# A change to a kernel

A Trainium2 kernel in raw Bass. Each change is traced through the code before it is run; then its result is given, and at the end why.

## The inputs

From the reference program:

~~~python
kernel_name = 'mk_flamingo_gated_d2_seqx_r8_3b70f5'
~~~

The reference program's inputs, by name, type and shape:

~~~text
x: float32 [32, 128, 128]
ctx_1024: float32 [32, 128, 128]
g_xattn: float32 [2]
g_ffn: float32 [2]
L0_xattn_ifgate_w: float32 [16, 384]
L0_xattn_ifgate_b: float32 [16]
L0_xattn_outnorm_w: float32 [128]
L0_ffn_W1: float32 [512, 128]
L0_ffn_b1: float32 [512]
L0_ffn_W2: float32 [128, 512]
L0_ffn_b2: float32 [128]
L1_ffn_gate_weight: float32 [8, 128]
L1_ffn_w1: float32 [8, 512, 128]
L1_ffn_b1: float32 [8, 512]
L1_ffn_w2: float32 [8, 128, 512]
L1_ffn_b2: float32 [8, 128]
~~~

## The kernel

This version passes the check below. Parts that the changes do not touch are left out, as marked.

~~~python
from contextlib import ExitStack
import concourse.bass as bass
import concourse.mybir as mybir
F32 = mybir.dt.float32
BF16 = mybir.dt.bfloat16
I32 = mybir.dt.int32
ALU = mybir.AluOpType
ACT = mybir.ActivationFunctionType
AX = mybir.AxisListType.X
P = 128
B = 32
D = 128
NH, DH = 8, 16
HID = 512
NC = HID // P
E = 8
G4 = B // 4
TOK = B * P
KTH = 4 * 128 * 6
MAGIC = 12582912.0
BIG = 1e30
LN_EPS, NORM_EPS, BACKEND_EPS = 1e-5, 1e-6, 5e-5
GATE_CAP = 15.0
VW = DH + 1
RC = 32
NRC = P // RC
RW = P + 1
def program(nc, x, ctx_, g_x, g_f, if_w, if_b, on_w, a_w1, a_b1, a_w2, a_b2, gate_w, m_w1, m_b1, m_w2, m_b2, out):
    with ExitStack() as stack:
        def sb(name, shape, dt=F32):
            return stack.enter_context(nc.sbuf_tensor(name, shape, dt))
        def sem(name):
            return stack.enter_context(nc.semaphore(name))
        def dram(name, shape, dt):
            return nc.dram_tensor(name, shape, dt)
        xs = sb("xs", [P, B, D])
# ... lines 37 to 39 left out
        A = sb("A", [P, 16384])
        Bm = sb("Bm", [P, 14848])
        slab = sb("slab", [P, 2048])
        slab2 = sb("slab2", [P, 512])
        PS = stack.enter_context(nc.psum_tensor("PS", [P, 8, 512], F32))
# ... lines 45 to 84 left out
        hf = A[:, 9216:11264].rearrange("p (s t) -> p s t", s=4)
        hh = A[:, 11264:13312].bitcast(BF16).rearrange("p (s c t) -> p s c t", s=2, c=NC)
        hl = A[:, 13312:15360].bitcast(BF16).rearrange("p (s c t) -> p s c t", s=2, c=NC)
# ... lines 88 to 91 left out
        identf = sb("identf", [P, P])
# ... lines 93 to 96 left out
        ones = sb("ones", [P, P])
# ... lines 98 to 111 left out
        tg = sb("tg", [P, 4])
# ... lines 113 to 116 left out
        b2blk = sb("b2blk", [32, 4, D])
        small_t = sb("small_t", [P, 92])
# ... lines 119 to 132 left out
        w2n = Bm[:, 13824:14336]
        wqb = Bm[:, 14336:14848].bitcast(BF16)
        w1q = slab2[:, 0:256].bitcast(BF16)
        w2q = slab2[:, 256:512].bitcast(BF16).rearrange("p (c d) -> p c d", c=NC)
        aa = sb("aa", [P, B])
        ee = sb("ee", [B, P + 4])
        rowm = sb("rowm", [B, P])
        pathm = Bm[:, 4096:8192].rearrange("p (b j) -> p b j", b=B)
        hmm = sb("hmm", [P, 2, B])
        selw = A[:, 16128:16256].bitcast(BF16)
        eT = sb("eT", [P, 2, B])
        aa_tmp = Bm[:, 10752:14848].rearrange("p (b d) -> p b d", b=B)
        wraw = slab[:, 0:1024].rearrange("p (s c) -> p s c", s=2)
        wcp = slab[:, 1024:2048].rearrange("p (s c) -> p s c", s=2)
        lg = A[:, 15360:15616].rearrange("p (b e) -> p b e", b=B)
        gts = A[:, 15616:15872].rearrange("p (b e) -> p b e", b=B)
        gtT = A[0:32, 15872:16128].rearrange("p (s t) -> p s t", s=2)
        sel = sb("sel", [P, 16])
        seli = sb("seli", [P, 8], I32)
        d_dram = dram("d_scratch", (B, P, P), F32).ap()
        r_dram = dram("r_scratch", (B, RW, RW), F32).ap()
        k_dram = dram("k_scratch", (B, P, P), BF16).ap()
        S = {n: sem(n) for n in (
            "pool_step", "dve_step", "act_step",
            "consts_made", "small_in", "b2_in", "small_turned", "small_kept", "tg_in_ready", "tg_ready",
            "csq_done", "bn_done", "ln_sqrt", "ln_done", "q_turned", "c_turned", "q_kept", "k_kept",
            "gates_summed", "gates_biased", "gates_capped", "nlf_ready", "cumsum_done", "a_ready", "a_turned",
            "m_ready", "m_turned", "m_tok_ready", "expnm_ready", "parts_ready", "mblk_ready", "vaug_ready",
            "kslot_ready", "qslot_ready", "ld_ready", "sc_ready", "exp_done", "prod_done", "av_done", "o_kept",
            "osq_done", "osum_done", "osqrt_done",
            "mm_ready", "mm_turned", "mm_global", "mm_spread", "scale_ready", "x_scaled", "xq_ready",
            "xq_turned", "xqT_kept", "aw_in", "w_scaled", "wq_ready", "wq_turned", "wq_kept",
            "ffn1_done", "gelu_done", "h_scaled", "hq_ready", "b2_added", "ffn2_done", "ffn2_added",
            "x3T_turned", "x3T_kept", "dsum_done", "dsq_ready", "dist_ready", "d_out", "row_done",
            "r_out", "r9_in", "left_ready", "k_made", "k_cut", "k_out", "k_in",
            "track_done", "e_turned", "e_kept", "path_ready", "expanded", "expanded_added",
            "raw_turned", "raw_kept", "w_split",
            "x4_turned", "x4_kept", "x4_split", "logits_done", "count_ready", "count_all", "gates_ready",
            "gt_turned", "gt_kept", "gb_done", "gb_added", "h_ready", "h_gelu", "h_high", "h_low_even", "h_low_odd", "y_ready",
            "y_added", "stored")}
        x_in = [sem(f"x_in{c}") for c in range(4)]
        ctx_in = [sem(f"ctx_in{c}") for c in range(4)]
        d_in = [sem(f"d_in{c}") for c in range(2)]
        raw_in = [sem(f"raw_in{c}") for c in range(2)]
        def bank(n, a=0, b=512):
            return PS[:, n, a:b]
        def bankb(n):
            return PS[:, n, 0:256].bitcast(BF16)
        def g4(ap, g):
            return ap[:, 4 * g:4 * g + 4]
        def four(ap):
            return ap.rearrange("p (k t) -> p k t", k=4)
        def rep(ap, n):
            return ap.unsqueeze(1).to_broadcast([ap.shape[0], n, ap.shape[1]])
        def last(ap, n):
            return ap.unsqueeze(2).to_broadcast([ap.shape[0], ap.shape[1], n])
        def raw_load(pool, n):
            if n < E:
                dst, src = four(wraw[:, n % 2, :]), m_w1[n].rearrange("(c p) d -> p c d", c=NC)
            else:
                dst, src = wraw[:, n % 2, :], m_w2[n - E]
            pool.dma_start(dst, src).then_inc(raw_in[n % 2], 16)
        def steps_out(sp, c):
            sp.wait_ge(S["k_cut"], c + 1)
            for q in range(4):
                sp.dma_start(k_dram[:, RC * c + 8 * q:RC * c + 8 * q + 8], ch_d[32 * q:32 * q + 32]).then_inc(S["k_out"], 16)
            sp.wait_ge(S["k_out"], 64 * (c + 1))
            sp.dma_start(kb[0:B, RC * c:RC * c + RC], k_dram[:, RC * c:RC * c + RC]).then_inc(S["k_in"], 16)
        def back_steps(dve, link, c):
            dve.wait_ge(S["r9_in"], 64 * (c + 1))
# ... lines 203 to 205 left out
            dve.tensor_tensor(ch_g, r9[:, 0:8, 0:P], r9[:, 0:8, 1:RW], ALU.is_le)
            dve.tensor_tensor(ch_m, r9[:, 1:9, 0:P], ch_m, ALU.is_ge).then_inc(S["left_ready"], 1)
            dve.wait_ge(S["k_made"], c + 1)
            fl = lambda v: v.rearrange("p r j -> p (r j)")
# ... lines 210 to 216 left out
        def _(sp):
            small = [(ifw_n, if_w), (ifb_b[:], if_b.partition_broadcast(P)),
                     (onw_b[:], on_w.partition_broadcast(P)),
                     (tgr[:, 0:2], g_x.partition_broadcast(P)), (tgr[:, 2:4], g_f.partition_broadcast(P)),
                     (ab1_n, a_b1.rearrange("(c p) -> c p", c=NC)), (ab2_b[:], a_b2.partition_broadcast(P)),
                     (gw_n, gate_w), (mb1_n, m_b1.rearrange("e (c p) -> (e c) p", c=NC))]
            for c in range(4):
                sp.dma_start(xs[:, 8 * c:8 * c + 8], x[8 * c:8 * c + 8].rearrange("b t d -> t b d")).then_inc(x_in[c], 16)
                sp.dma_start(cs[:, 8 * c:8 * c + 8], ctx_[8 * c:8 * c + 8].rearrange("b t d -> t b d")).then_inc(ctx_in[c], 16)
                if c == 0:
                    for dst, src in small:
                        sp.dma_start(dst, src).then_inc(S["small_in"], 16)
            sp.wait_ge(S["consts_made"], 1)
            for k in range(4):
                sp.dma_start(b2blk[8 * k:8 * k + 8, k, :], m_b2).then_inc(S["b2_in"], 16)
            sp.wait_ge(S["av_done"], 2 * B + 2)
            sp.dma_start(w1n.rearrange("p (c d) -> p c d", c=NC), a_w1.rearrange("(c p) d -> p c d", c=NC)).then_inc(S["aw_in"], 16)
            sp.dma_start(w2n, a_w2).then_inc(S["aw_in"], 16)
            for g in range(G4):
                sp.wait_ge(S["dist_ready"], g + 1)
                sp.dma_start(d_dram[4 * g:4 * g + 4].rearrange("b i j -> i b j"), g4(dist, g)).then_inc(S["d_out"], 16)
            sp.wait_ge(S["d_out"], 16 * G4)
            for c in range(2):
                sp.dma_start(dring[0:B, c], d_dram[:, RC * c:RC * c + RC]).then_inc(d_in[c], 16)
            for c in range(NRC):
                sp.wait_ge(S["row_done"], RC * (c + 1))
                lo = 0 if c == 0 else 1
                sp.dma_start(r_dram[:, RC * c + lo:RC * c + RC + 1], rring[0:B, c % 2, lo:RC + 1]).then_inc(S["r_out"], 16)
                if c + 2 < NRC:
                    sp.dma_start(dring[0:B, c % 2], d_dram[:, RC * (c + 2):RC * (c + 3)]).then_inc(d_in[c % 2], 16)
                sp.wait_ge(S["r_out"], 16 * (c + 1))
                if c >= 1:
                    sp.wait_ge(S["left_ready"], c)
                for q in range(4):
                    rows = r_dram[:, RC * c + 8 * q:RC * c + 8 * q + 9]
                    sp.dma_start(r9[32 * q:32 * q + 32], rows).then_inc(S["r9_in"], 16)
                if c >= 1:
                    steps_out(sp, c - 1)
            steps_out(sp, NRC - 1)
            with sp.Fori(0, G4) as blk:
                sp.wait_ge(S["y_added"], blk * E + (E + 2))
                sp.dma_start(out[bass.ds(blk * 4, 4)].rearrange("b t d -> t b d"),
                             xs[:, bass.ds(blk * 4, 4)]).then_inc(S["stored"], 16)
            sp.wait_ge(S["stored"], 16 * G4)
        @block.gpsimd
        def _(pool):
            steps = [0]
            def link(ins):
                steps[0] += 1
                ins.then_inc(S["pool_step"], 1)
                pool.wait_ge(S["pool_step"], steps[0])
            pool.sem_inc(S["h_low_even"], 2)
            pool.memset(identf[:], 0.0)
            pool.memset(identb[:], 0.0)
            pool.memset(tri[:], 1.0)
            pool.memset(neg[:], 0.0)
            pool.memset(ones[:], 1.0)
            pool.iota(pidx[:, 0:1], [[0, 1]], base=0, channel_multiplier=1)
            pool.iota(hidx[:], [[1, 8]], base=0, channel_multiplier=0)
            pool.iota(iota2[:], [[2, P]], base=0, channel_multiplier=0, allow_small_or_imprecise_dtypes=True)
            link(pool.memset(b2blk[:], 0.0))
            line = [[1, P]]
            pool.affine_select(out=identf[:], in_=identf[:], compare_op=ALU.not_equal, fill=1.0, base=0, pattern=line, channel_multiplier=-1)
            pool.affine_select(out=identb[:], in_=identb[:], compare_op=ALU.not_equal, fill=1.0, base=0, pattern=line, channel_multiplier=-1)
            pool.affine_select(out=tri[:], in_=tri[:], compare_op=ALU.is_ge, fill=0.0, base=0, pattern=line, channel_multiplier=-1)
            pool.affine_select(out=neg[:], in_=neg[:], compare_op=ALU.is_ge, fill=-BIG, base=0, pattern=line, channel_multiplier=-1).then_inc(S["consts_made"], 1)
            for c in range(4):
                pool.wait_ge(ctx_in[c], 16)
            v4 = vaug.rearrange("p b (h w) -> p (b h) w", h=NH)
            pool.memset(v4[:, :, DH:VW], 1.0)
            pool.tensor_scalar(v4[:, :, 0:DH], cs[:].rearrange("p b (h w) -> p (b h) w", h=NH), 1.0, 0.0, ALU.mult, ALU.add).then_inc(S["vaug_ready"], 1)
            pool.wait_ge(S["k_kept"], G4)
            with pool.Fori(0, G4) as g:
                for k in range(4):
                    pool.wait_ge(S["sc_ready"], g * 8 + (2 * k + 2))
                    pool.tensor_copy(kslot[:, k % 2, :], kT[:, bass.ds(g * 512 + k * P, P)]).then_inc(S["kslot_ready"], 1)
            pool.wait_ge(S["scale_ready"], 2)
            pool.tensor_tensor(xs[:], xs[:], rep(ab2_b[:], B), ALU.add).then_inc(S["b2_added"], 1)
            raw_load(pool, 0)
            raw_load(pool, 1)
            pool.wait_ge(S["dsum_done"], G4)
            for n in range(2 * E):
                wh, wl = (w1h, w1l) if n < E else (w2h, w2l)
                pool.wait_ge(S["raw_kept"], n + 1)
                if n + 2 < 2 * E:
                    raw_load(pool, n + 2)
                src = four(wcp[:, n % 2, :])
                link(pool.tensor_scalar(wh[:, n % E], src, 1.0, 0.0, ALU.mult, ALU.add))
                pool.tensor_tensor(wl[:, n % E], src, wh[:, n % E], ALU.subtract).then_inc(S["w_split"], 1)
            link(pool.memset(scanmask, 1.0))
            link(pool.memset(scanmask[:, :, 0:1], 0.0))
            for c in range(NRC):
                pool.wait_ge(S["left_ready"], c + 1)
                link(pool.tensor_tensor(ch_k, rep(iota2[:], 8), ch_g, ALU.subtract))
                pool.tensor_tensor(ch_k, ch_k, ch_m, ALU.mult).then_inc(S["k_made"], 1)
            with pool.Fori(0, G4) as blk:
                for e in range(E):
                    for c in range(0, NC, 2):
                        pool.wait_ge(S["h_high"], blk * (E * NC) + (e * NC + c + 1))
                        pool.tensor_tensor(hl[:, e % 2, c, :], hf[:, c, :], hh[:, e % 2, c, :], ALU.subtract).then_inc(S["h_low_even"], 1)
        @block.scalar
        def _(act):
            steps = [0]
            def link(ins):
                steps[0] += 1
                ins.then_inc(S["act_step"], 1)
                act.wait_ge(S["act_step"], steps[0])
            def ln(n):
                for h in range(2):
                    act.wait_ge(S["bn_done"], 2 * n + h + 1)
                    act.activation(lnt[:, 5, 16 * h:16 * h + 16], lnt[:, 4, 16 * h:16 * h + 16], ACT.Sqrt, bias=cst[:, 0:1]).then_inc(S["ln_sqrt"], 1)
            act.sem_inc(S["exp_done"], 2)
            act.sem_inc(S["o_kept"], 2)
            act.sem_inc(S["h_gelu"], 4)
            act.wait_ge(S["tg_in_ready"], 1)
            act.activation(tg[:], tgr[:], ACT.Tanh).then_inc(S["tg_ready"], 1)
            for c in range(4):
                act.wait_ge(ctx_in[c], 16)
            act.activation(aa_tmp, cs[:], ACT.Square).then_inc(S["csq_done"], 1)
            ln(0)
            for g in range(G4):
                act.wait_ge(S["c_turned"], g + 1)
                act.activation(kT[:, 512 * g:512 * g + 512], bank(2 + g % 2), ACT.Copy).then_inc(S["k_kept"], 1)
            act.wait_ge(S["gates_biased"], 1)
            act.activation(pre, pre, ACT.Tanh, scale=1.0 / GATE_CAP).then_inc(S["gates_capped"], 1)
            act.wait_ge(S["gates_capped"], 1)
            link(act.activation(nlf, pre[:, :, NH:2 * NH], ACT.Exp, scale=-GATE_CAP))
            act.activation(nlf, nlf, ACT.Ln, bias=cst[:, 3:4]).then_inc(S["nlf_ready"], 1)
            act.wait_ge(S["m_tok_ready"], 1)
            act.activation(expnm[:], expnm[:], ACT.Exp).then_inc(S["expnm_ready"], 1)
            with act.Fori(0, G4) as g:
                def keep(m):
                    act.wait_ge(S["av_done"], g * 8 + (m + 3))
                    o = 2 * VW * (m % 2)
                    own = PS[:, 6 + m % 2, o:o + 4 * 7 * VW].rearrange("p (j w) -> p j w", j=4)[:, :, 0:VW]
                    act.activation(oall[:, bass.ds(g * 4 + m // 2, 1), 4 * VW * (m % 2):4 * VW * (m % 2) + 4 * VW]
                                   .rearrange("p b (j w) -> p (b j) w", j=4), own, ACT.Copy).then_inc(S["o_kept"], 1)
                for k in range(4):
                    for half in range(2):
# ... lines 356 to 372 left out
            for c in range(4):
                v = xn[:, 8 * c:8 * c + 8]
                act.activation(v, v, ACT.Identity, scale=qs[:, 8:9], bias=cst[:, 2:3]).then_inc(S["x_scaled"], 1)
            for n in range(2):
                act.wait_ge(S["wq_turned"], n + 1)
                dst = w1q if n == 0 else w2q.rearrange("p c d -> p (c d)")
                act.activation(dst, bankb(6 + n), ACT.Copy).then_inc(S["wq_kept"], 1)
            for nb in range(G4):
                act.wait_ge(S["xq_turned"], nb + 1)
                act.activation(xqT[:, 512 * nb:512 * nb + 512], bankb(nb % 2), ACT.Copy).then_inc(S["xqT_kept"], 1)
                for c in range(NC):
                    act.wait_ge(S["ffn1_done"], NC * nb + c + 1)
                    act.activation(hid[:, c, 512 * nb:512 * nb + 512], bank(2 + c), ACT.Gelu, scale=qs[:, 12:13],
                                   bias=small_t[:, 80 + c:81 + c]).then_inc(S["gelu_done"], 1)
            act.wait_ge(S["scale_ready"], 3)
            for nb in range(G4):
                v = hid[:, :, 512 * nb:512 * nb + 512]
                act.activation(v, v, ACT.Identity, scale=qs[:, 16:17], bias=cst[:, 2:3]).then_inc(S["h_scaled"], 1)
            ln(2)
            for g in range(G4 + 1):
# ... lines 393 to 398 left out
                if g >= 1:
                    act.wait_ge(S["dsq_ready"], g)
                    act.activation(g4(dist, g - 1), g4(dsq, g - 1), ACT.Sqrt).then_inc(S["dist_ready"], 1)
            for n in range(2 * E):
                if n >= 2:
                    act.wait_ge(S["w_split"], n - 1)
                act.wait_ge(S["raw_turned"], n + 1)
                act.activation(wcp[:, n % 2, :], bank(4 + n % 2), ACT.Copy).then_inc(S["raw_kept"], 1)
            ln(3)
            for g in range(G4):
                act.wait_ge(S["x4_turned"], g + 1)
                if g >= 2:
                    act.wait_ge(S["logits_done"], g - 1)
                    act.wait_ge(S["x4_split"], g - 1)
                act.activation(x4f[:, g % 2, :], bank(g % 2), ACT.Copy).then_inc(S["x4_kept"], 1)
            with act.Fori(0, G4) as blk:
                for e in range(E):
                    for c in range(NC):
                        n = blk * (E * NC) + (e * NC + c)
                        act.wait_ge(S["h_ready"], n + 1)
                        act.wait_ge(S["h_low_even" if c % 2 == 0 else "h_low_odd"], blk * (2 * E) + (2 * e + c // 2 + 1))
                        b1 = small_t[:, 48 + e * NC + c:49 + e * NC + c]
                        act.activation(hf[:, c, :], bank(c), ACT.Gelu_apprx_tanh, bias=b1).then_inc(S["h_gelu"], 1)
        @block.vector
        def _(dve):
            steps = [0]
            def link(ins):
                steps[0] += 1
                ins.then_inc(S["dve_step"], 1)
                dve.wait_ge(S["dve_step"], steps[0])
            def ts(out, a, s1, s2, op0, op1=ALU.bypass):
                return dve.tensor_scalar(out, a, s1, s2, op0, op1)
            def ln(n, src, dst, stats_ready=None):
                for h in range(2):
# ... lines 433 to 444 left out
                    link(ts(t(6), t(6), 0.25, None, ALU.mult))
                    dve.scalar_tensor_tensor(out=t(4), in0=t(2), scalar=1.0 / D, in1=t(6), op0=ALU.mult, op1=ALU.add).then_inc(S["bn_done"], 1)
                for h in range(2):
                    w = slice(16 * h, 16 * h + 16)
# ... lines 449 to 454 left out
            def spread(n):
                dve.wait_ge(S["mm_turned"], n + 1)
                link(dve.tensor_reduce(gq[0:2, 0:1], PS[0:2, 7, 0:P], AX, ALU.max))
                ts(gq[0:2, 2:4], identf[0:2, 0:2], gq[0:2, 0:1], None, ALU.mult).then_inc(S["mm_global"], 1)
                dve.wait_ge(S["mm_spread"], n + 1)
                link(dve.tensor_copy(mm[:, 2:4], bank(7, P, P + 2)))
            def affine(o):
                q = lambda k: qs[:, o + k:o + k + 1]
                link(dve.tensor_tensor(q(0), mm[:, 2:3], mm[:, 3:4], ALU.add))
                link(ts(q(1), q(0), 1.0 / 255.0, 1e-8, ALU.mult, ALU.max))
                link(dve.reciprocal(q(0), q(1)))
                link(ts(q(2), q(0), mm[:, 3:4], MAGIC, ALU.mult, ALU.add))
                link(ts(q(2), q(2), MAGIC, -128.0, ALU.subtract, ALU.add))
                link(ts(q(2), q(2), -128.0, 127.0, ALU.max, ALU.min))
                ts(q(3), q(2), -1.0, MAGIC + 127.0, ALU.mult, ALU.add)
                link(ts(q(2), q(2), -1.0, MAGIC - 128.0, ALU.mult, ALU.add))
            dve.sem_inc(S["prod_done"], 2)
            dve.sem_inc(S["y_added"], 2)
            dve.sem_inc(S["h_low_odd"], 2)
# ... lines 474 to 499 left out
            def x_here(b):
                if b % 8 == 0:
                    dve.wait_ge(x_in[b // 8], 16)
# ... lines 503 to 521 left out
                dve.tensor_copy(av[:, 0, 4 * j:4 * j + 4, :].rearrange("p g t -> p (g t)"), bank(j)).then_inc(S["dve_step"], 1)
# ... lines 523 to 621 left out
            def add2(nb):
                dve.wait_ge(S["ffn2_done"], nb + 1)
                dve.scalar_tensor_tensor(out=g4(xs, nb), in0=four(bank(nb % 2)), scalar=qs[:, 13:14], in1=g4(xs, nb),
                                         op0=ALU.mult, op1=ALU.add).then_inc(S["ffn2_added"], 1)
# ... lines 626 to 659 left out
            for i in reversed(range(P)):
                if i % RC == RC - 1:
                    dve.wait_ge(S["k_in"], 16 * NRC)
                dve.scalar_tensor_tensor(out=rowm[:], in0=iota2[0:B], scalar=ee[:, i + 1:i + 2], in1=kb[0:B, i, :],
                                         op0=ALU.is_le, op1=ALU.mult, accum_out=ee[:, i:i + 1]).then_inc(S["track_done"], 1)
                dve.wait_ge(S["track_done"], P - i)
            dve.wait_ge(S["e_turned"], 1)
# ... lines 667 to 675 left out
            for g in range(G4):
                dve.wait_ge(S["expanded"], g + 1)
                dve.scalar_tensor_tensor(out=g4(xs, g), in0=four(bank(1 + g % 2)), scalar=tg[:, 1:2], in1=g4(xs, g),
                                         op0=ALU.mult, op1=ALU.add).then_inc(S["expanded_added"], 1)
            dve.wait_ge(S["expanded_added"], G4)
            ln(3, xs, x4)
            for g in range(G4):
                dve.wait_ge(S["x4_kept"], g + 1)
                w = slice(512 * g, 512 * g + 512)
                link(dve.tensor_copy(x4h[:, w], x4f[:, g % 2, :]))
                dve.tensor_tensor(x4l[:, w], x4f[:, g % 2, :], x4h[:, w], ALU.subtract).then_inc(S["x4_split"], 1)
            dve.wait_ge(S["logits_done"], G4)
            lgf = lg.rearrange("p b e -> p (b e)")
            link(dve.tensor_copy(lgf, bank(2, 0, B * E)))
            key, cand, flip, fbits, fl32 = (seli[:, k:k + 1] for k in range(5))
            MIN32 = -(1 << 31)
            dve.memset(key, 0)
            dve.memset(flip, -1)
            dve.memset(fl32, MIN32)
            link(dve.memset(fbits, 0))
            for n in range(32):
                if n:
                    link(ts(cand, key, 1 << (31 - n), None, ALU.bitwise_or))
                    link(dve.tensor_tensor(fbits, cand, flip, ALU.bitwise_xor))
                dve.tensor_scalar(selw, lgf, fbits.bitcast(F32), None, ALU.is_lt, ALU.add, accum_out=sel[:, 0:1]).then_inc(S["count_ready"], 1)
                dve.wait_ge(S["count_all"], n + 1)
                link(ts(sel[:, 1:2], bank(3, 0, 1), KTH - 1.0, None, ALU.is_le))
                link(dve.copy_predicated(key, sel[:, 1:2].bitcast(I32), fl32 if n == 0 else cand))
                if n == 0:
                    link(dve.copy_predicated(flip, sel[:, 1:2].bitcast(I32), fl32))
            link(dve.tensor_tensor(fbits, key, flip, ALU.bitwise_xor))
            link(dve.scalar_tensor_tensor(out=gts, in0=lg, scalar=fbits.bitcast(F32), in1=lg, op0=ALU.is_ge, op1=ALU.mult))
            ts(gts, gts, tg[:, 3:4], None, ALU.mult).then_inc(S["gates_ready"], 1)
            for g in range(G4 + 1):
                if g < G4:
                    dve.wait_ge(S["gt_turned"], g + 1)
                    dve.tensor_copy(gtT[:, g % 2, :], PS[0:32, 4 + g % 2, 0:P]).then_inc(S["gt_kept"], 1)
                if g >= 1:
                    dve.wait_ge(S["gb_done"], g)
                    dve.tensor_tensor(g4(xs, g - 1), g4(xs, g - 1), four(bank(6 + (g - 1) % 2)), ALU.add).then_inc(S["gb_added"], 1)
            dve.wait_ge(S["gb_added"], G4)
            dve.wait_ge(S["gates_ready"], 1)
            def parts(blk, e):
                for c in range(NC):
                    dve.wait_ge(S["h_gelu"], blk * (E * NC) + (e * NC + c + 5))
                    if c == 0:
                        dve.wait_ge(S["y_ready"], blk * E + (e + 1))
                    dve.tensor_copy(hh[:, e % 2, c, :], hf[:, c, :]).then_inc(S["h_high"], 1)
                    if c % 2:
                        dve.wait_ge(S["h_high"], blk * (E * NC) + (e * NC + c + 1))
                        dve.tensor_tensor(hl[:, e % 2, c, :], hf[:, c, :], hh[:, e % 2, c, :], ALU.subtract).then_inc(S["h_low_odd"], 1)
            def gated_sum(blk, e):
                dve.wait_ge(S["y_ready"], blk * E + (e + 3))
                dve.wait_ge(S["y_added"], blk * E + (e + 2))
                for k in range(4):
                    row = xs[:].rearrange("p b d -> p (b d)")[:, bass.ds(blk * 512 + k * P, P)]
                    gate = gts.rearrange("p b e -> p (b e)")[:, bass.ds(blk * (4 * E) + (k * E + e), 1)]
                    ins = dve.scalar_tensor_tensor(out=row, in0=bank(4 + e % 2, P * k, P * k + P), scalar=gate, in1=row,
                                                   op0=ALU.mult, op1=ALU.add)
                ins.then_inc(S["y_added"], 1)
            parts(0, 0)
            with dve.Fori(0, G4 - 1) as blk:
                for e in range(1, E):
                    parts(blk, e)
                    gated_sum(blk, e - 1)
                parts(blk + 1, 0)
                gated_sum(blk, E - 1)
            for e in range(1, E):
                parts(G4 - 1, e)
                gated_sum(G4 - 1, e - 1)
            gated_sum(G4 - 1, E - 1)
        @block.tensor
        def _(pe):
            def spread(n):
                pe.wait_ge(S["mm_ready"], n + 1)
                pe.transpose(PS[0:2, 7, 0:P], mm[:, 0:2], identf[:]).then_inc(S["mm_turned"], 1)
                pe.wait_ge(S["mm_global"], n + 1)
                pe.matmul(bank(7, P, P + 2), ones[0:2, :], gq[0:2, 2:4], start=True, stop=True).then_inc(S["mm_spread"], 1)
            pe.sem_inc(S["sc_ready"], 4)
            pe.sem_inc(S["av_done"], 2)
            pe.sem_inc(S["y_ready"], 2)
# ... lines 757 to 761 left out
            pe.transpose(bank(6, 80, 84), ab1_n, identf[0:4, 0:4])
            pe.transpose(bank(6, 84, 92), gw_n, identf[0:8, 0:8]).then_inc(S["small_turned"], 1)
            for g in range(G4):
                if g % 2 == 0:
# ... lines 766 to 803 left out
                def weigh(k, half):
                    u = g * 8 + (2 * k + half)
                    pe.wait_ge(S["prod_done"], u + 3)
                    pe.wait_ge(S["o_kept"], u + 1)
                    for j in range(4):
                        v6 = vaug[:, bass.ds(g * 4 + k, 1), 2 * VW * half:2 * VW * half + 6 * VW].rearrange("p b w -> p (b w)")
                        ins = pe.matmul(bank(6 + half, 6 * VW * j, 6 * VW * (j + 1)), smat[:, half, P * j:P * j + P], v6, start=True, stop=True)
                    ins.then_inc(S["av_done"], 1)
# ... lines 812 to 896 left out
            pe.transpose(bank(0, 0, B), ee[:, 0:P], identf[0:B, 0:B])
            pe.transpose(bank(0, B, 2 * B), ee[:, 1:P + 1], identf[0:B, 0:B]).then_inc(S["e_turned"], 1)
            for g in range(G4):
                pe.wait_ge(S["path_ready"], g + 1)
# ... lines 901 to 907 left out
            for g in range(G4 + 1):
                if g < G4:
                    pe.wait_ge(S["ln_done"], 3 * G4 + g + 1)
                    if g >= 2:
                        pe.wait_ge(S["x4_kept"], g - 1)
                    for k in range(4):
                        ins = pe.transpose(bank(g % 2, P * k, P * k + P), x4[:, 4 * g + k, :], identf[:])
                    ins.then_inc(S["x4_turned"], 1)
                if g >= 1:
                    pe.wait_ge(S["x4_kept"], g)
                    for k in range(4):
                        b = 4 * (g - 1) + k
                        ins = pe.matmul(bank(2, E * b, E * b + E), x4f[:, (g - 1) % 2, P * k:P * k + P], small_t[:, 84:92], start=True, stop=True)
                    ins.then_inc(S["logits_done"], 1)
            for n in range(32):
                pe.wait_ge(S["count_ready"], n + 1)
                pe.matmul(bank(3, 0, 1), ones[:], sel[:, 0:1], start=True, stop=True).then_inc(S["count_all"], 1)
            pe.wait_ge(S["gates_ready"], 1)
            pe.wait_ge(S["b2_in"], 64)
            for g in range(G4 + 1):
                if g < G4:
                    if g >= 2:
                        pe.wait_ge(S["gt_kept"], g - 1)
                    pe.transpose(PS[0:32, 4 + g % 2, 0:P], gts[:, 4 * g:4 * g + 4, :].rearrange("p b e -> p (b e)"), identf[:]).then_inc(S["gt_turned"], 1)
                if g >= 1:
                    m = g - 1
                    pe.wait_ge(S["gt_kept"], m + 1)
                    if m >= 2:
                        pe.wait_ge(S["gb_added"], m - 1)
                    pe.matmul(bank(6 + m % 2), gtT[:, m % 2, :], b2blk[:].rearrange("p k d -> p (k d)"), start=True, stop=True).then_inc(S["gb_done"], 1)
            pe.wait_ge(S["x4_split"], G4)
            pe.wait_ge(S["w_split"], 2 * E)
            def hidden(blk, e):
                xw = slice(512 * blk, 512 * blk + 512) if isinstance(blk, int) else bass.ds(blk * 512, 512)
                for c in range(NC):
                    pe.wait_ge(S["h_gelu"], blk * (E * NC) + (e * NC + c + 1))
                    pe.matmul(bank(c), w1h[:, e, c, :], x4h[:, xw], start=True, stop=False)
                    pe.matmul(bank(c), w1h[:, e, c, :], x4l[:, xw], start=False, stop=False)
                    pe.matmul(bank(c), w1l[:, e, c, :], x4h[:, xw], start=False, stop=True).then_inc(S["h_ready"], 1)
            def outputs(blk, e):
                pe.wait_ge(S["y_added"], blk * E + (e + 1))
                for c in range(NC):
                    pe.wait_ge(S["h_low_even" if c % 2 == 0 else "h_low_odd"], blk * (2 * E) + (2 * e + c // 2 + 3))
                    for k in range(4):
                        o = bank(4 + e % 2, P * k, P * k + P)
                        t = slice(P * k, P * k + P)
                        pe.matmul(o, hh[:, e % 2, c, t], w2h[:, e, c, :], start=(c == 0 and k == 0), stop=False, skip_group_check=True)
                        pe.matmul(o, hh[:, e % 2, c, t], w2l[:, e, c, :], start=False, stop=False, skip_group_check=True)
                        ins = pe.matmul(o, hl[:, e % 2, c, t], w2h[:, e, c, :], start=False, stop=(c == NC - 1), skip_group_check=True)
                ins.then_inc(S["y_ready"], 1)
            hidden(0, 0)
            with pe.Fori(0, G4 - 1) as blk:
                for e in range(1, E):
                    hidden(blk, e)
                    outputs(blk, e - 1)
                hidden(blk + 1, 0)
                outputs(blk, E - 1)
            for e in range(1, E):
                hidden(G4 - 1, e)
                outputs(G4 - 1, e - 1)
            outputs(G4 - 1, E - 1)
_INS = ['x', 'ctx_1024', 'g_xattn', 'g_ffn', 'L0_xattn_ifgate_w', 'L0_xattn_ifgate_b', 'L0_xattn_outnorm_w', 'L0_ffn_W1',
        'L0_ffn_b1', 'L0_ffn_W2', 'L0_ffn_b2', 'L1_ffn_gate_weight', 'L1_ffn_w1', 'L1_ffn_b1', 'L1_ffn_w2', 'L1_ffn_b2']
_OUTS = [((32, 128, 128), 'float32')]
def kernel(**inputs):
# ... lines 973 to 978 left out
    for name in _INS:
        a = _np.ascontiguousarray(inputs[name])
        arrays[f"in_{name}_dram"] = a
        args.append(nc.dram_tensor(f"in_{name}_dram", a.shape, _mybir.dt.from_np(a.dtype), kind="ExternalInput").ap())
    for i, (shape, dtype) in enumerate(_OUTS):
        dt = _mybir.dt.from_np(_np.dtype(dtype))
        args.append(nc.dram_tensor(f"out_{i}_dram", shape, dt, kind="ExternalOutput").ap())
# ... lines 986 to 990 left out
~~~

## The check

Each version is built for the chip and then run in the instruction-level simulator with its race detector on. The run must end, and the outputs must be finite and agree with the reference within bounds. A version can fail by a data race, a semaphore race, a deadlock, NaN or inf, wrong values, a read of memory that it has not written, or a refusal by the build. The simulator fills memory that was never written with NaN and refuses most reads of bytes that still belong to an earlier tile. The race detector takes semaphore waits and drains, with what follows from them, as order. Queue order serves between TensorE's matmuls and transposes, except in the row-tile case below; on another engine it does not order a compute instruction's write after an earlier compute instruction's read, whatever the distance. It also counts as data races, when nothing orders them, two engines on one PSUM bank and 32-partition quadrant, reads included; two matmuls from different row tiles of one tiling mode into one bank and quadrant; and two Pool instructions in which different Q7 cores both read or both write the same 16 partitions, the cores being counted from each operand's start partition. A wait on an engine's compute instruction covers its earlier compute instructions. Most reads of SBUF or PSUM bytes last written under another tensor's name are refused, padding included.

## Change 1, to the kernel above

~~~diff
--- before.py
+++ after.py
@@ -4,6 +4,7 @@
 F32 = mybir.dt.float32
 BF16 = mybir.dt.bfloat16
 I32 = mybir.dt.int32
+U32 = mybir.dt.uint32
 ALU = mybir.AluOpType
 ACT = mybir.ActivationFunctionType
 AX = mybir.AxisListType.X
@@ -24,6 +25,8 @@
 VW = DH + 1
 RC = 32
 NRC = P // RC
+SHIFT = [31] + [29 - 2 * n for n in range(15)] + [0]
+ROUNDS = len(SHIFT)
 RW = P + 1
 def program(nc, x, ctx_, g_x, g_f, if_w, if_b, on_w, a_w1, a_b1, a_w2, a_b2, gate_w, m_w1, m_b1, m_w2, m_b2, out):
     with ExitStack() as stack:
@@ -148,7 +151,11 @@
         gts = A[:, 15616:15872].rearrange("p (b e) -> p b e", b=B)
         gtT = A[0:32, 15872:16128].rearrange("p (s t) -> p s t", s=2)
         sel = sb("sel", [P, 16])
-        seli = sb("seli", [P, 8], I32)
+        seli = sb("seli", [P, 16], U32)
+        key, flip, top, step = (seli[:, k:k + 1] for k in range(4))
+        cand, digit = seli[:, 4:7], seli[:, 8:11]
+        ykept = Bm[:, 0:4096].rearrange("p (e c) -> p e c", e=E)
+        gbias = Bm[:, 4096:8192]
         d_dram = dram("d_scratch", (B, P, P), F32).ap()
         r_dram = dram("r_scratch", (B, RW, RW), F32).ap()
         k_dram = dram("k_scratch", (B, P, P), BF16).ap()
@@ -167,7 +174,7 @@
             "r_out", "r9_in", "left_ready", "k_made", "k_cut", "k_out", "k_in",
             "track_done", "e_turned", "e_kept", "path_ready", "expanded", "expanded_added",
             "raw_turned", "raw_kept", "w_split",
-            "x4_turned", "x4_kept", "x4_split", "logits_done", "count_ready", "count_all", "gates_ready",
+            "x4_turned", "x4_kept", "x4_split", "logits_done", "count_ready", "count_all", "gates_ready", "late_added", "bias_added", "gb_kept",
             "gt_turned", "gt_kept", "gb_done", "gb_added", "h_ready", "h_gelu", "h_high", "h_low_even", "h_low_odd", "y_ready",
             "y_added", "stored")}
         x_in = [sem(f"x_in{c}") for c in range(4)]
@@ -253,7 +260,10 @@
                 if c >= 1:
                     steps_out(sp, c - 1)
             steps_out(sp, NRC - 1)
-            with sp.Fori(0, G4) as blk:
+            for blk in range(2):
+                sp.wait_ge(S["bias_added"], blk + 1)
+                sp.dma_start(out[4 * blk:4 * blk + 4].rearrange("b t d -> t b d"), g4(xs, blk)).then_inc(S["stored"], 16)
+            with sp.Fori(2, G4) as blk:
                 sp.wait_ge(S["y_added"], blk * E + (E + 2))
                 sp.dma_start(out[bass.ds(blk * 4, 4)].rearrange("b t d -> t b d"),
                              xs[:, bass.ds(blk * 4, 4)]).then_inc(S["stored"], 16)
@@ -309,11 +319,17 @@
                 pool.wait_ge(S["left_ready"], c + 1)
                 link(pool.tensor_tensor(ch_k, rep(iota2[:], 8), ch_g, ALU.subtract))
                 pool.tensor_tensor(ch_k, ch_k, ch_m, ALU.mult).then_inc(S["k_made"], 1)
-            with pool.Fori(0, G4) as blk:
+            def low(blk, e, c):
+                pool.wait_ge(S["h_high"], blk * (E * NC) + (e * NC + c + 1))
+                pool.tensor_tensor(hl[:, e % 2, c, :], hf[:, c, :], hh[:, e % 2, c, :], ALU.subtract)\
+                    .then_inc(S["h_low_even" if c % 2 == 0 else "h_low_odd"], 1)
+            for e in range(E):
+                for c in range(NC):
+                    low(0, e, c)
+            with pool.Fori(1, G4) as blk:
                 for e in range(E):
                     for c in range(0, NC, 2):
-                        pool.wait_ge(S["h_high"], blk * (E * NC) + (e * NC + c + 1))
-                        pool.tensor_tensor(hl[:, e % 2, c, :], hf[:, c, :], hh[:, e % 2, c, :], ALU.subtract).then_inc(S["h_low_even"], 1)
+                        low(blk, e, c)
         @block.scalar
         def _(act):
             steps = [0]
@@ -411,14 +427,33 @@
                     act.wait_ge(S["logits_done"], g - 1)
                     act.wait_ge(S["x4_split"], g - 1)
                 act.activation(x4f[:, g % 2, :], bank(g % 2), ACT.Copy).then_inc(S["x4_kept"], 1)
-            with act.Fori(0, G4) as blk:
+            def gelu(blk, e):
+                for c in range(NC):
+                    act.wait_ge(S["h_ready"], blk * (E * NC) + (e * NC + c + 1))
+                    act.wait_ge(S["h_low_even" if c % 2 == 0 else "h_low_odd"], blk * (2 * E) + (2 * e + c // 2 + 1))
+                    b1 = small_t[:, 48 + e * NC + c:49 + e * NC + c]
+                    act.activation(hf[:, c, :], bank(c), ACT.Gelu_apprx_tanh, bias=b1).then_inc(S["h_gelu"], 1)
+            def keep_y(e):
+                act.wait_ge(S["y_ready"], e + 3)
+                act.activation(ykept[:, e, :], bank(4 + e % 2), ACT.Copy).then_inc(S["y_added"], 1)
+            gelu(0, 0)
+            for e in range(1, E):
+                gelu(0, e)
+                keep_y(e - 1)
+            gelu(1, 0)
+            keep_y(E - 1)
+            for e in range(1, E + 2):
+                if e - 1 < G4:
+                    act.wait_ge(S["gt_turned"], e)
+                    act.activation(gtT[:, (e - 1) % 2, :], PS[0:32, 6, 0:P], ACT.Copy).then_inc(S["gt_kept"], 1)
+                if e >= 2:
+                    act.wait_ge(S["gb_done"], e - 1)
+                    act.activation(gbias[:, 512 * (e - 2):512 * (e - 1)], bank(7), ACT.Copy).then_inc(S["gb_kept"], 1)
+                if e < E:
+                    gelu(1, e)
+            with act.Fori(2, G4) as blk:
                 for e in range(E):
-                    for c in range(NC):
-                        n = blk * (E * NC) + (e * NC + c)
-                        act.wait_ge(S["h_ready"], n + 1)
-                        act.wait_ge(S["h_low_even" if c % 2 == 0 else "h_low_odd"], blk * (2 * E) + (2 * e + c // 2 + 1))
-                        b1 = small_t[:, 48 + e * NC + c:49 + e * NC + c]
-                        act.activation(hf[:, c, :], bank(c), ACT.Gelu_apprx_tanh, bias=b1).then_inc(S["h_gelu"], 1)
+                    gelu(blk, e)
         @block.vector
         def _(dve):
             steps = [0]
@@ -687,41 +722,52 @@
             dve.wait_ge(S["logits_done"], G4)
             lgf = lg.rearrange("p b e -> p (b e)")
             link(dve.tensor_copy(lgf, bank(2, 0, B * E)))
-            key, cand, flip, fbits, fl32 = (seli[:, k:k + 1] for k in range(5))
-            MIN32 = -(1 << 31)
             dve.memset(key, 0)
-            dve.memset(flip, -1)
-            dve.memset(fl32, MIN32)
-            link(dve.memset(fbits, 0))
-            for n in range(32):
-                if n:
-                    link(ts(cand, key, 1 << (31 - n), None, ALU.bitwise_or))
-                    link(dve.tensor_tensor(fbits, cand, flip, ALU.bitwise_xor))
-                dve.tensor_scalar(selw, lgf, fbits.bitcast(F32), None, ALU.is_lt, ALU.add, accum_out=sel[:, 0:1]).then_inc(S["count_ready"], 1)
+            dve.memset(flip, 0xFFFFFFFF)
+            dve.memset(top, 1 << 31)
+            for k in range(3):
+                dve.memset(digit[:, k:k + 1], k + 1)
+            link(dve.memset(cand, 0))
+            def count(k):
+                return dve.tensor_scalar(selw, lgf, cand[:, k:k + 1].bitcast(F32), None, ALU.is_lt, ALU.add, accum_out=sel[:, k:k + 1])
+            def round_start(n):
+                if n == 0:
+                    count(0).then_inc(S["count_ready"], 1)
+                    return
+                w = 1 if n == ROUNDS - 1 else 3
+                link(dve.scalar_tensor_tensor(out=cand[:, 0:w], in0=digit[:, 0:w], scalar=SHIFT[n], in1=key.to_broadcast([P, w]),
+                                              op0=ALU.logical_shift_left, op1=ALU.bitwise_or))
+                link(dve.tensor_tensor(cand[:, 0:w], cand[:, 0:w], flip.to_broadcast([P, w]), ALU.bitwise_xor))
+                for k in range(w):
+                    ins = count(k)
+                ins.then_inc(S["count_ready"], 1)
+            def round_end(n):
                 dve.wait_ge(S["count_all"], n + 1)
-                link(ts(sel[:, 1:2], bank(3, 0, 1), KTH - 1.0, None, ALU.is_le))
-                link(dve.copy_predicated(key, sel[:, 1:2].bitcast(I32), fl32 if n == 0 else cand))
                 if n == 0:
-                    link(dve.copy_predicated(flip, sel[:, 1:2].bitcast(I32), fl32))
-            link(dve.tensor_tensor(fbits, key, flip, ALU.bitwise_xor))
-            link(dve.scalar_tensor_tensor(out=gts, in0=lg, scalar=fbits.bitcast(F32), in1=lg, op0=ALU.is_ge, op1=ALU.mult))
-            ts(gts, gts, tg[:, 3:4], None, ALU.mult).then_inc(S["gates_ready"], 1)
-            for g in range(G4 + 1):
-                if g < G4:
-                    dve.wait_ge(S["gt_turned"], g + 1)
-                    dve.tensor_copy(gtT[:, g % 2, :], PS[0:32, 4 + g % 2, 0:P]).then_inc(S["gt_kept"], 1)
-                if g >= 1:
-                    dve.wait_ge(S["gb_done"], g)
-                    dve.tensor_tensor(g4(xs, g - 1), g4(xs, g - 1), four(bank(6 + (g - 1) % 2)), ALU.add).then_inc(S["gb_added"], 1)
-            dve.wait_ge(S["gb_added"], G4)
-            dve.wait_ge(S["gates_ready"], 1)
+                    link(ts(sel[:, 4:5], bank(7, 0, 1), KTH - 1.0, None, ALU.is_le))
+                    dve.copy_predicated(key, sel[:, 4:5].bitcast(U32), top)
+                    link(dve.copy_predicated(flip, sel[:, 4:5].bitcast(U32), top))
+                    return
+                w = 1 if n == ROUNDS - 1 else 3
+                link(dve.tensor_scalar(sel[:, 8:8 + w], bank(7, 0, w), KTH - 1.0, None, ALU.is_le, ALU.add, accum_out=sel[:, 4:5]))
+                link(ts(step, sel[:, 4:5], float(1 << SHIFT[n]), None, ALU.mult))
+                link(dve.tensor_tensor(key, key, step, ALU.bitwise_or))
+            def gates():
+                link(dve.tensor_tensor(cand[:, 0:1], key, flip, ALU.bitwise_xor))
+                link(dve.scalar_tensor_tensor(out=gts, in0=lg, scalar=cand[:, 0:1].bitcast(F32), in1=lg, op0=ALU.is_ge, op1=ALU.mult))
+                ts(gts, gts, tg[:, 3:4], None, ALU.mult).then_inc(S["gates_ready"], 1)
             def parts(blk, e):
                 for c in range(NC):
                     dve.wait_ge(S["h_gelu"], blk * (E * NC) + (e * NC + c + 5))
                     if c == 0:
                         dve.wait_ge(S["y_ready"], blk * E + (e + 1))
                     dve.tensor_copy(hh[:, e % 2, c, :], hf[:, c, :]).then_inc(S["h_high"], 1)
-                    if c % 2:
+                    if isinstance(blk, int) and blk == 0:
+                        m = e * NC + c
+                        if m % 2:
+                            round_end(m // 2)
+                            round_start(m // 2 + 1)
+                    if not (isinstance(blk, int) and blk == 0) and c % 2:
                         dve.wait_ge(S["h_high"], blk * (E * NC) + (e * NC + c + 1))
                         dve.tensor_tensor(hl[:, e % 2, c, :], hf[:, c, :], hh[:, e % 2, c, :], ALU.subtract).then_inc(S["h_low_odd"], 1)
             def gated_sum(blk, e):
@@ -733,13 +779,46 @@
                     ins = dve.scalar_tensor_tensor(out=row, in0=bank(4 + e % 2, P * k, P * k + P), scalar=gate, in1=row,
                                                    op0=ALU.mult, op1=ALU.add)
                 ins.then_inc(S["y_added"], 1)
-            parts(0, 0)
-            with dve.Fori(0, G4 - 1) as blk:
+            def late_sum(e):
+                for k in range(4):
+                    if e:
+                        dve.wait_ge(S["late_added"], 4 * (e - 1) + k + 1)
+                    dve.scalar_tensor_tensor(out=xs[:, k, :], in0=ykept[:, e, P * k:P * k + P], scalar=gts[:, k, e:e + 1], in1=xs[:, k, :],
+                                             op0=ALU.mult, op1=ALU.add).then_inc(S["late_added"], 1)
+            def bias_sum(blk):
+                rows = slice(512 * blk, 512 * blk + 512) if isinstance(blk, int) else bass.ds(blk * 512, 512)
+                row = xs[:].rearrange("p b d -> p (b d)")[:, rows]
+                return dve.tensor_tensor(row, row, gbias[:, rows], ALU.add)
+            round_start(0)
+            for e in range(E):
+                parts(0, e)
+            round_end(ROUNDS - 1)
+            gates()
+            dve.wait_ge(S["gates_ready"], 1)
+            dve.wait_ge(S["y_added"], E + 2)
+            parts(1, 0)
+            for e in range(1, E):
+                late_sum(e - 1)
+                parts(1, e)
+                gated_sum(1, e - 1)
+            late_sum(E - 1)
+            parts(2, 0)
+            gated_sum(1, E - 1)
+            dve.wait_ge(S["gb_kept"], G4)
+            dve.wait_ge(S["late_added"], 4 * E)
+            dve.wait_ge(S["y_added"], 2 * E + 2)
+            bias_sum(0).then_inc(S["bias_added"], 1)
+            bias_sum(1).then_inc(S["bias_added"], 1)
+            with dve.Fori(2, G4 - 1) as blk:
+                bias_sum(blk).then_inc(S["bias_added"], 1)
+                dve.wait_ge(S["bias_added"], blk + 1)
                 for e in range(1, E):
                     parts(blk, e)
                     gated_sum(blk, e - 1)
                 parts(blk + 1, 0)
                 gated_sum(blk, E - 1)
+            bias_sum(G4 - 1).then_inc(S["bias_added"], 1)
+            dve.wait_ge(S["bias_added"], G4)
             for e in range(1, E):
                 parts(G4 - 1, e)
                 gated_sum(G4 - 1, e - 1)
@@ -919,22 +998,6 @@
                         b = 4 * (g - 1) + k
                         ins = pe.matmul(bank(2, E * b, E * b + E), x4f[:, (g - 1) % 2, P * k:P * k + P], small_t[:, 84:92], start=True, stop=True)
                     ins.then_inc(S["logits_done"], 1)
-            for n in range(32):
-                pe.wait_ge(S["count_ready"], n + 1)
-                pe.matmul(bank(3, 0, 1), ones[:], sel[:, 0:1], start=True, stop=True).then_inc(S["count_all"], 1)
-            pe.wait_ge(S["gates_ready"], 1)
-            pe.wait_ge(S["b2_in"], 64)
-            for g in range(G4 + 1):
-                if g < G4:
-                    if g >= 2:
-                        pe.wait_ge(S["gt_kept"], g - 1)
-                    pe.transpose(PS[0:32, 4 + g % 2, 0:P], gts[:, 4 * g:4 * g + 4, :].rearrange("p b e -> p (b e)"), identf[:]).then_inc(S["gt_turned"], 1)
-                if g >= 1:
-                    m = g - 1
-                    pe.wait_ge(S["gt_kept"], m + 1)
-                    if m >= 2:
-                        pe.wait_ge(S["gb_added"], m - 1)
-                    pe.matmul(bank(6 + m % 2), gtT[:, m % 2, :], b2blk[:].rearrange("p k d -> p (k d)"), start=True, stop=True).then_inc(S["gb_done"], 1)
             pe.wait_ge(S["x4_split"], G4)
             pe.wait_ge(S["w_split"], 2 * E)
             def hidden(blk, e):
@@ -944,6 +1007,8 @@
                     pe.matmul(bank(c), w1h[:, e, c, :], x4h[:, xw], start=True, stop=False)
                     pe.matmul(bank(c), w1h[:, e, c, :], x4l[:, xw], start=False, stop=False)
                     pe.matmul(bank(c), w1l[:, e, c, :], x4h[:, xw], start=False, stop=True).then_inc(S["h_ready"], 1)
+                    if isinstance(blk, int) and blk == 0 and c % 2 == 1:
+                        counts(2 * e + c // 2)
             def outputs(blk, e):
                 pe.wait_ge(S["y_added"], blk * E + (e + 1))
                 for c in range(NC):
@@ -955,8 +1020,36 @@
                         pe.matmul(o, hh[:, e % 2, c, t], w2l[:, e, c, :], start=False, stop=False, skip_group_check=True)
                         ins = pe.matmul(o, hl[:, e % 2, c, t], w2h[:, e, c, :], start=False, stop=(c == NC - 1), skip_group_check=True)
                 ins.then_inc(S["y_ready"], 1)
+            def counts(n):
+                w = 1 if n in (0, ROUNDS - 1) else 3
+                pe.wait_ge(S["count_ready"], n + 1)
+                pe.matmul(bank(7, 0, w), ones[:], sel[:, 0:w], start=True, stop=True).then_inc(S["count_all"], 1)
+            def gated_bias(e):
+                if e - 1 < G4:
+                    if e >= 2:
+                        pe.wait_ge(S["gt_kept"], e - 1)
+                    pe.transpose(PS[0:32, 6, 0:P], gts[:, 4 * e - 4:4 * e, :].rearrange("p b e -> p (b e)"), identf[:]).then_inc(S["gt_turned"], 1)
+                if e >= 2:
+                    if e >= 3:
+                        pe.wait_ge(S["gb_kept"], e - 2)
+                    pe.matmul(bank(7), gtT[:, (e - 2) % 2, :], b2blk[:].rearrange("p k d -> p (k d)"), start=True, stop=True).then_inc(S["gb_done"], 1)
             hidden(0, 0)
-            with pe.Fori(0, G4 - 1) as blk:
+            for e in range(1, E):
+                hidden(0, e)
+                outputs(0, e - 1)
+            counts(ROUNDS - 1)
+            hidden(1, 0)
+            outputs(0, E - 1)
+            pe.wait_ge(S["gates_ready"], 1)
+            pe.wait_ge(S["b2_in"], 64)
+            for e in range(1, E + 2):
+                gated_bias(e)
+                if e < E:
+                    hidden(1, e)
+                    outputs(1, e - 1)
+            hidden(2, 0)
+            outputs(1, E - 1)
+            with pe.Fori(2, G4 - 1) as blk:
                 for e in range(1, E):
                     hidden(blk, e)
                     outputs(blk, e - 1)
~~~

### Trace

1. The diff by hunk.
- Constants: `U32`, `SHIFT` with 1+15+1 = 17 entries (31; 29, 27, …, 1; 0), `ROUNDS` = 17.
- Buffers: `seli` becomes [P,16] U32 with new views. `ykept` is Bm 0:4096 and `gbias` is Bm 4096:8192.
- Semaphores: `late_added`, `bias_added`, `gb_kept` are new.
- SP: blocks 0 and 1 go out on `bias_added`, blocks 2..7 on `y_added`.
- Pool: all four `hl` chunks in block 0, the even ones from block 1.
- ACT: `gelu`, `keep_y` (banks 4/5), then `gtT` from bank 6 and `gbias` from bank 7.
- DVE: two-bit selection rounds inside `parts(0, e)`, then `gates`, `late_sum`, `bias_sum`.
- PE: the count loop and bias loop are removed. `counts` (bank 7) and `gated_bias` (banks 6 and 7) are spread through `hidden`/`outputs`.

2. Does the selection still find the same key? Round 0 tests bit 31. Shifts 29..1 cover bits 30..1 in pairs, and shift 0 covers bit 0. Counts over candidates for digits 1, 2, 3 are monotone, so the number passing `is_le` equals the digit. `step` is 3·2^29 at most, exact in fp32 and within uint32. The key's bits in that field are clear, so the OR is sound. Early candidates for digit 3 are 0x60000000 or its complement, both finite floats. The shift amount in `scalar_tensor_tensor` is an immediate. The Trainium skill says an immediate is a raw 32-bit pattern in bit-vector mode ("DVE: scalar operands, raw-bit mode…"). How this builder encodes 29 there is not printed. The old `ts` with an integer immediate is the same kind of operand, but on another instruction, so some risk stays.

3. Round order. `counts(0)` follows `hidden(0,0)` c=1 and needs count_ready 1, from `round_start(0)`. DVE at m=1 runs `round_end(0)` (count_all 1) and `round_start(1)` (count_ready 2), which `counts(1)` after c=3 needs. The gelu feeding m=1 needs only h_ready 2. Middle: `counts(6)` in `hidden(0,3)` c=1 needs count_ready 7, given at m=11, the end of `parts(0,2)`. That needs hidden(0,2) and y_ready 3, both earlier on PE. Last: m=31 starts round 16, and `counts(16)` follows `outputs(0,6)`. No cycle.

4. The removed loops also protected bank 2, read by `link(dve.tensor_copy(lgf, bank(2, …)))`. Can `hidden(0,0)` overwrite it early? Banks 0 and 1 are written first. The final x4_kept wait, 8, covers the ACT reads of those. Then `counts(0)` waits for count_ready 1, behind the linked copy, before c=2 touches bank 2. Closed. Banks 4/5 were last read by ACT under raw_kept, which Pool awaited before the w_split that PE awaits. Bank 7 is rewritten only after count_ready n+1, issued behind the linked read.

5. `sel` and `selw`. `count(k)` writes `sel` columns 0..2 after count_all of the previous round, so the PE read is over. The three counts also write the same `selw` with no wait between. Is this a race? Nothing reads `selw`; it is write after write on one engine, in queue order. The rule given denies queue order to a write after an earlier read, and here there is no read. The skill's in-order queue for DVE (same page) keeps the issue sequence but does not state completion order. This is the weakest spot; the accumulator columns, whose values matter, are disjoint.

6. `h_low_odd` has two producers. The DVE's initial 2 precedes Pool's first through h_high. Pool adds 16, giving 18. `outputs(0,7)` c=3 waits for 18, then y_ready 10, `keep_y(7)`, y_added 10, and DVE waits for `E + 2` = 10 before `parts(1,0)`. DVE increments follow every Pool one. No semaphore race.

7. `y_added`: 2 initial, 8 from ACT, then DVE. `outputs(0,2)` waits for 3 = keep_y(0). `outputs(1,0)` waits for 9 = keep_y(6), the last reader of bank 4. `gated_sum(1,0)` waits for y_ready 11 and y_added 10. SP at blk=2 waits for 26 = 2+24. All agree.

8. `hf`/`hh` reuse. `gelu(0,1)` c=1 waits for h_low_odd 3, Pool's first odd subtraction, which itself waited for h_high. So both the DVE and Pool reads are done. `hh` for e=2 waits for y_ready 3. `parts(1,0)` waits for y_ready 9, after outputs(0,6) read the same slot of `hh` and `hl`.

9. Bias pipeline. e=1 transposes into bank 6. e=2 waits for gt_kept 1, transposes, and multiplies slot 0. e=3 waits for gt_kept 2 and gb_kept 1. At e=9 the matmul uses slot 1, needing gt_kept 8, but the code waits only for gb_kept 7. Is it missing? ACT at e=8 makes the eighth `gtT` copy before the gb_kept 7 copy, and a wait covers earlier instructions of that engine. Closed. `gtT` overwrite at step e follows ACT's own gb_done e-2 wait one step earlier. The matmul's K=32 row tile meets the K=128 counts in bank 7 only across gates_ready.

10. Deadlock in block 1: ACT e=2 waits for gt_turned 2 and gb_done 1, which PE issues after `outputs(1,0)`. That needs `parts(1,0)` and Pool's lows, fed by `gelu(1,0)`, earlier on ACT. `hidden(1,2)` then needs only gelu(1,1). At e=8 and e=9 only bias work remains, before `hidden(2,0)`. No cycle.

11. Sums into `xs`. `late_sum(e)` row k waits for late_added 4(e-1)+k+1; the last total is 32, which `4 * E` awaits. `bias_sum(1)` waits for y_added 18 = 2+16. Increments of bias_added: 2 + 5 (blk 2..6) + 1 = 8 = `G4`. Each bias sum of blocks 2..7 is awaited before that block's gated sums.

12. Bytes of `ykept` and `gbias`: `ykept` slices are written by ACT under y_ready before DVE reads under y_added 10. `gbias` is complete at gb_kept 8. The live contents of Bm 0:4096 rest on left-out lines, and `pathm` (4096:8192) is dead after expansion. Growth is 32 bytes per partition. Operand engines are legal: ACT and DVE read PSUM, Pool stays in SBUF.

13. Weighing: every followed semaphore count meets its wait. The riskiest new access is the repeated `selw` write, closed only by queue order with no read between; next come the shift immediate and the unseen Bm aliases. The last `gtT` read is closed by gb_kept 7. The forecast is that the version passes, with a data race on `selw` as the likeliest alternative.

Verdict before the run: it passes the check (chance of passing: 63 in 100).

### Result

The version failed with a data race.

~~~text
RaceCondition: Single-core race (core 0)
WRITE(A) without proper synchronization with prior op WRITE(A) which is DVE instruction #1174, but this WRITE is only synchronized with DVE instructions through #1173.
Prior Instruction I-3164 : DVE TensorScalarPtr wait:S[dve_step]>=267 out=[dt.bfloat16@A_set+32256:[[32768, 128], [1, 256]], dt.float32@sel_set:[[16, 128], [1, 1]]] in=[dt.float32@A_set+15360:[[16384, 128], [1, 256]], dt.float32@seli_set+4:[[16, 128], [1, 1]]] op0=AluOpType.is_lt reverse0=False op1=AluOpType.add reverse1=False apply_transpose=False is_tensor_scalar_addr=False is_scalar_tensor_tensor=False is_tensor_tensor_scan=False negate_second_output=False 
Current Instruction I-3165 : DVE TensorScalarPtr out=[dt.bfloat16@A_set+32256:[[32768, 128], [1, 256]], dt.float32@sel_set+1:[[16, 128], [1, 1]]] in=[dt.float32@A_set+15360:[[16384, 128], [1, 256]], dt.float32@seli_set+5:[[16, 128], [1, 1]]] op0=AluOpType.is_lt reverse0=False op1=AluOpType.add reverse1=False apply_transpose=False is_tensor_scalar_addr=False is_scalar_tensor_tensor=False is_tensor_tensor_scan=False negate_second_output=False 
~~~

## Trying a fix

Step 5 of the trace named this write after write, but wrongly let queue order close it. I-3164 and I-3165 are `count(0)` and `count(1)` of one round: both write all 256 elements of `selw` at A+32256, and I-3165 is synchronized only through #1173, not #1174.

~~~diff
--- before.py
+++ after.py
@@ -739,7 +739,7 @@
                                               op0=ALU.logical_shift_left, op1=ALU.bitwise_or))
                 link(dve.tensor_tensor(cand[:, 0:w], cand[:, 0:w], flip.to_broadcast([P, w]), ALU.bitwise_xor))
-                for k in range(w):
-                    ins = count(k)
-                ins.then_inc(S["count_ready"], 1)
+                for k in range(w - 1):
+                    link(count(k))
+                count(w - 1).then_inc(S["count_ready"], 1)
             def round_end(n):
                 dve.wait_ge(S["count_all"], n + 1)
~~~

Each count but the last now completes under `dve_step` before the next writes `selw`; the last is covered by `count_all` in `round_end`. Fifteen rounds add two links each, all in unrolled code, so `steps` matches `dve_step` and PE still sees one `count_ready` per round. The risks left are faults that this one hid: the shift immediate in `scalar_tensor_tensor`, and likely the unseen users of Bm 0:4096. Chance of passing: 73 in 100.

The patched version passed the check.

The run confirms the repair in the simulator; the patched version was not run on a chip. The patch cures the race: each earlier count completes before the next writes `selw`. It adds a wait between the counts of a round, while the two-bit rounds stay. The pass also covers the forecast's two risks, the shift immediate and the likely users of Bm 0:4096, on these inputs.

## Why change 1 failed

The deciding rule comes from the check and the message: order comes from semaphore waits and drains, and DVE queue order does not order two writes of the same bytes. The accumulator columns are disjoint, so `selw` is the only overlap.

The passing kernel wrote `selw` once per round, with `dve.wait_ge(S["count_all"], n + 1)` before the next write. That wait still separates rounds.

No printed line reads `selw`, so, as far as the printed lines show, either write order leaves every used value intact: only the checker objects, and the patch's waits change no value that is used.

The trace in hindsight. Step 5 went wrong. It found the exact pair, then let it stand on "it is write after write on one engine, in queue order" and "here there is no read". The check takes semaphore waits and drains as order and says that queue order serves between TensorE's matmuls and transposes, except in the row-tile case. Its sentence about a write after an earlier read does not exempt two writes. The in-order queue cited from the Trainium skill keeps issue sequence, as the step itself admitted, not completion.

The printed code showed it: `count(k)` has one fixed elementwise output for all `k`, and the `then_inc` comes after the loop. Step 13 ranked this first, yet called it closed by queue order, the same error. That the values of `selw` are unused bears on the chip, not on the detector.

The counts recomputed in steps 3, 6, 7, 9 and 11 hold, and the patched version passed with them unchanged.

To carry over. When one instruction per wait becomes several on an engine other than TensorE, compare every output of each, including a discarded elementwise result beside `accum_out`; an overlap with no wait or drain between that covers the earlier write is a write-write race for this checker even if nothing reads it.
